# Two-layer graph network: attention message passing, normalisation and expert feed-forward layers

A Trainium2 kernel in raw Bass, and a series of changes to it. Each change is traced through the code, then its result is given.

Python code fills one instruction list per engine in `Queues`; each `op` counts on its engine's semaphore, each `dma` adds 16 to a slot's semaphore, and the returned tokens serve as waits. `Ring` hands out SBUF tiles and PSUM banks together with the tokens that freed them, `pipeline` interleaves generators, and `Q.barrier` makes engines wait for each other's last counts before the arena `AR` is reset. In `gnn`, edge scores are formed from gathers and one-hot matmuls, a forward and a backward segmented scan give each segment's maximum, and ScalarE takes the exponential. The loop `step` then gathers 128 source rows per tile, TensorE sums them per destination in PSUM, and VectorE adds the sums into `Yf` at a block offset read from registers. Dense mixing, routing and expert layers around `gnn` work on the 49 blocks of `X`.

## The inputs

The reference program's inputs, by name, type and shape:

~~~text
x: float32 [6250, 256]
src: int32 [106250]
dst: int32 [106250]
L0_gnn_W: float32 [256, 8, 32]
L0_gnn_att_src: float32 [8, 32]
L0_gnn_att_dst: float32 [8, 32]
L0_gnn_bias: float32 [256]
L0_mix_Wqkv: float32 [768, 256]
L0_mix_ln1_g: float32 [256]
L0_mix_ln1_b: float32 [256]
L0_mix_W1: float32 [256, 256]
L0_mix_b1: float32 [256]
L0_mix_W2: float32 [256, 256]
L0_mix_b2: float32 [256]
L0_mix_ln2_g: float32 [256]
L0_mix_ln2_b: float32 [256]
L0_ffn_router_w: float32 [8, 256]
L0_ffn_w1: float32 [8, 256, 256]
L0_ffn_b1: float32 [8, 256]
L0_ffn_w2: float32 [8, 256, 256]
L0_ffn_b2: float32 [8, 256]
L1_gnn_W1: float32 [4, 64, 256]
L1_gnn_a1: float32 [4, 128]
L1_gnn_W2: float32 [256, 256]
L1_gnn_a2: float32 [512]
L1_mix_W_qkv: float32 [256, 768]
L1_mix_b_qkv: float32 [768]
L1_mix_W_out: float32 [256, 256]
L1_mix_b_out: float32 [256]
L1_ffn_W1: float32 [256, 1024]
L1_ffn_b1: float32 [1024]
L1_ffn_Wg: float32 [1024, 8]
L1_ffn_bg: float32 [8]
L1_ffn_Wd: float32 [8, 1024, 256]
L1_ffn_bd: float32 [8, 256]
~~~

## The kernel

This version passes the check below. Parts that the changes do not touch are left out, as marked.

~~~python
from contextlib import ExitStack
import numpy as np
import concourse.bass as bass
from concourse import mybir
F32 = mybir.dt.float32
I32 = mybir.dt.int32
U32 = mybir.dt.uint32
BF16 = mybir.dt.bfloat16
ALU = mybir.AluOpType
ACT = mybir.ActivationFunctionType
AX = mybir.AxisListType
N = 6250
NB = 49
NP = NB * 128
LAST = N - 48 * 128
E = 106250
NT = 832
NS = NT + 48
NSP = 896
NW = 37
BIG = 1e30
ENGINES = ("sync", "scalar", "vector", "tensor", "gpsimd")
class Queues:
    def __init__(self, nc, ctx):
        self.nc, self.ctx = nc, ctx
        self.q = {e: [] for e in ENGINES}
        self.n_sems = 0
        self.sem = {}
        self.count = {}
        self.dmas = []
        self.phase("p")
    def new_sem(self, name):
        self.n_sems += 1
        return self.ctx.enter_context(self.nc.semaphore(f"{name}_{self.n_sems}"))
    def phase(self, name, engines=ENGINES):
        for e in engines:
            self.sem[e] = self.new_sem(f"{name}_{e}")
            self.count[e] = 0
    def op(self, eng, fns, *waits):
        if not isinstance(fns, (list, tuple)):
            fns = [fns]
        self.count[eng] += 1
        self.q[eng].append(([w for w in waits if w], fns, self.sem[eng], 1))
        return (self.sem[eng], self.count[eng])
    def free(self, eng, fn):
        self.q[eng].append(([], [fn], None, 0))
    def last(self, eng):
        return (self.sem[eng], self.count[eng]) if self.count[eng] else None
    def dma(self, eng, slot, fn, *waits):
        slot.n += 16
        self.q[eng].append(([w for w in waits if w], [fn], slot.sem, 16))
        return (slot.sem, slot.n)
    def barrier(self, name, *slots, pool=True):
        engines = ENGINES if pool else ENGINES[:-1]
        marks = [self.last(e) for e in engines] + [(s.sem, s.n) for s in slots if s.n]
        for e in engines:
            self.q[e].append(([m for m in marks if m], [], None, 0))
        self.phase(name, engines)
    def play(self, eng, e):
        seen = {}
        for waits, fns, sem, inc in self.q[eng]:
            for s, v in waits:
                if seen.get(id(s), 0) < v:
                    e.wait_ge(s, v)
                    seen[id(s)] = v
            for f in fns:
                r = f(e)
            if inc:
                r.then_inc(sem, inc)
class Slot:
    def __init__(self, Q, name):
        self.sem, self.n = Q.new_sem(name), 0
class Ring:
    def __init__(self, aps):
        self.aps, self.i = aps, 0
        self.freed = [() for _ in aps]
    def get(self):
        k = self.i % len(self.aps)
        self.i += 1
        assert self.freed[k] is not None, "a buffer is still in use"
        w, self.freed[k] = self.freed[k], None
        return k, self.aps[k], w
    def free(self, k, *tokens):
        self.freed[k] = tokens
def pipeline(gens):
    gens, live = list(gens), []
    while gens or live:
        if gens:
            live.append(gens.pop(0))
        for g in list(live):
            try:
                next(g)
            except StopIteration:
                live.remove(g)
class Arena:
    def __init__(self, t, size):
        self.t, self.size, self.at = t, size, 0
    def reset(self, at=0):
        self.at = at
    def take(self, *shape, dt=F32):
        n = int(np.prod(shape))
        words = n if dt in (F32, I32, U32) else (n + 1) // 2
        words += words % 2
        assert self.at + words <= self.size, (self.at, words, self.size)
        v = self.t[:, self.at:self.at + words]
        self.at += words
        if dt != F32:
            v = v.bitcast(dt)
        v = v[:, 0:n]
        if len(shape) == 2:
            v = v.rearrange("p (a b) -> p a b", b=shape[1])
        elif len(shape) == 3:
            v = v.rearrange("p (a b c) -> p a b c", b=shape[1], c=shape[2])
        return v
def program(nc, A, out, debug=None):
    ctx = ExitStack()
    with ctx:
        def sb(name, shape, dt=F32):
            return ctx.enter_context(nc.sbuf_tensor(name, shape, dt))
        Q = Queues(nc, ctx)
        op, dma = Q.op, Q.dma
        X = sb("X", [128, NB, 256])
        ART = sb("AR", [128, 33500])
        AR = Arena(ART, 33500)
        ident = sb("ident", [128, 128])
        iota_n = sb("iota_n", [128, 128])
        iota8 = sb("iota8", [128, 8])
        ones = sb("ones", [128, 8])
        hmask = sb("hmask", [128, 132])
        eps = sb("eps", [128, 1])
        REL = sb("REL", [128, NSP])
        SRCI = sb("SRCI", [128, NSP], I32)
        HI = sb("HI", [128, NSP])
        WORDS = sb("WORDS", [1, NW], I32)
        iota_p = sb("iota_p", [128, 1])
        ADS = sb("ADS", [128, NB * 8])
        ASS = sb("ASS", [128, NB])
        AD3 = sb("AD3", [128, NB * 32], BF16)
        AS3 = [sb(f"AS3_{i}", [128, NB], BF16) for i in range(3)]
        FAX = sb("FAX", [128, 392])
        rows4 = sb("rows4", [1, 4, 128])
        MV = sb("MV", [128, NB, 2])
        RS = sb("RS", [128, NB])
        BN = sb("BN", [128, 8, 6])
        banks = [ctx.enter_context(nc.psum_tensor(f"ps{i}", [128, 512], F32)) for i in range(8)]
        def scratch(name, shape, dt=F32):
            return nc.dram_tensor(name, shape, dt, kind="Internal").ap()
        D_se = scratch("D_se", (NT, 128), I32)
        D_de = scratch("D_de", (NT, 128), I32)
        D_b = scratch("D_b", (7, 128), I32)
        D_rel = scratch("D_rel", (NSP, 128), BF16)
        D_lo = scratch("D_lo", (NSP, 128), BF16)
        D_key = scratch("D_key", (NSP * 128 + 2, 1))
        D_h = scratch("D_h", (NP, 256))
        D_as8 = scratch("D_as8", (NP, 8))
        D_z = scratch("D_z", (NP, 256))
        D_as4 = scratch("D_as4", (NP, 4))
        D_z2 = scratch("D_z2", (NP, 256))
        D_as1 = scratch("D_as1", (NP, 1))
        slots = [Slot(Q, f"d{i}") for i in range(12)]
        wslots = [Slot(Q, f"w{i}") for i in range(4)]
        D_xt = scratch("D_xt", (NP, 260))
        D_idx = scratch("D_idx", (NP, 1), I32)
        oslot8 = [Slot(Q, f"o{i}") for i in range(8)]
        ARK = sb("ARK", [128, 256])
        O0 = sb("O0", [128, NB])
        gslots = [Slot(Q, f"g{i}") for i in range(12)]
        def copy_act(o, i):
            return lambda e: e.activation(o, i, ACT.Copy)
        def tt(o, a, b, f):
            return lambda e: e.tensor_tensor(o, a, b, f)
        def ts(o, a, s1, s2, f1, f2=None):
            if f2 is None:
                return lambda e: e.tensor_scalar(o, a, s1, None, f1)
            return lambda e: e.tensor_scalar(o, a, s1, s2, f1, f2)
        def stt(o, a, s, b, f1, f2):
            return lambda e: e.scalar_tensor_tensor(out=o, in0=a, scalar=s, in1=b, op0=f1, op1=f2)
        def rcp(o, i):
            return lambda e: e.reciprocal(o, i)
        def top8(o, i):
            return lambda e: e.max(o, i)
        def top8_at(o, v, i):
            return lambda e: e.max_index(o, v, i)
        def gelu(o, i, b):
            return lambda e: e.activation(o, i, ACT.Gelu, bias=b)
        def cp(o, i):
            return lambda e: e.tensor_copy(o, i)
        def mm(o, l, r, start=True, stop=True):
            return lambda e: e.matmul(o, l, r, start=start, stop=stop)
        def tr(o, i, k=128):
            return lambda e: e.transpose(o, i, ident[0:k, 0:k])
        def chain(*fns):
            t = None
            for f in fns:
                t = op("vector", f, Q.last("vector"))
            return t
        class Loader:
            def __init__(self):
                self.toks = []
            def load(self, o, i):
                s = slots[len(self.toks) % len(slots)]
                self.toks.append(dma("sync", s, lambda e: e.dma_start(o, i), (s.sem, s.n) if s.n else None))
                return self.toks[-1]
        L = Loader()
# ... lines 205 to 209 left out
        AR.reset()
        padi = AR.take(2, 246, dt=I32)
        sval = AR.take(7)
        gi = AR.take(NT, dt=I32)
        gf = AR.take(NT)
        it = AR.take(NT)
# ... lines 216 to 218 left out
        tsf = AR.take(7)
        tsi = AR.take(7, dt=I32)
        bsf = AR.take(7)
        bsi = AR.take(7, dt=I32)
# ... lines 223 to 303 left out
        def stats():
            for b in range(NB):
                op("vector", (lambda b: lambda e: e.bn_stats(BN[:, b % 8, :], X[:, b, :]))(b), Q.last("vector"))
                op("vector", (lambda b: lambda e: e.bn_aggr(MV[:, b, :], BN[:, b % 8, :]))(b), Q.last("vector"))
        def rstd():
            a = op("scalar", lambda e: e.activation(RS[:, :], MV[:, :, 1], ACT.Sqrt, bias=eps[:, 0:1]), Q.last("vector"))
            return op("vector", lambda e: e.reciprocal(RS[:, :], RS[:, :]), a)
        def ring(n, *shape):
            return Ring([AR.take(*shape) for _ in range(n)])
        def xn_of(o, b):
            return ts(o, X[:, b, :], MV[:, b, 0:1], RS[:, b:b + 1], ALU.subtract, ALU.mult)
        def transposed(src_of, dstT, r_x, r_ps, *w):
            toks = [None] * NB
            def one(b):
                k, xt, fw = r_x.get()
                v = op("vector", src_of(b, xt), *fw, *w)
                yield
                kp, ps, fp = r_ps.get()
                pe = op("tensor", [tr(ps[:, 0:128], xt[:, 0:128]), tr(ps[:, 128:256], xt[:, 128:256])], v, *fp)
                r_x.free(k, pe)
                yield
                a = op("scalar", copy_act(dstT[:, :, 128 * b:128 * b + 128], ps[:, 0:256].rearrange("p (k t) -> p k t", k=2)), pe)
                r_ps.free(kp, a)
                toks[b] = a
            pipeline(one(b) for b in range(NB))
            return toks
        def att_columns(WA, base, W_view, a_src, a_dst, H, L):
            D = 256 // H
            tmp = AR.take(256)
            wb = AR.take(2, 256)
            t = [L.load(wb[:, 0, :], a_src.partition_broadcast(128)), L.load(wb[:, 1, :], a_dst.partition_broadcast(128))]
            r = None
            for k in range(2):
                for n in range(2):
                    op("vector", tt(tmp[:, :], W_view[:, k, 0:256], wb[:, n, :], ALU.mult), *L.toks, Q.last("vector"))
                    r = chain((lambda k, n: lambda e: e.tensor_reduce(WA[:, k, base + n * H:base + (n + 1) * H], tmp[:, :].rearrange("p (h d) -> p h d", h=H), AX.X, ALU.add))(k, n))
            return r
        def tables(XT, toks, WA, H, D_row, D_as, ADS, r_o, r_ps, wslots, *w):
            def one(b):
                kp, ps, fp = r_ps.get()
                pe = op("tensor", [mm(ps[:, 0:256 + 2 * H], XT[:, k, 128 * b:128 * b + 128], WA[:, k, 0:256 + 2 * H], k == 0, k == 1) for k in range(2)], toks[b], *w, *fp)
                yield
                ko, o, fo = r_o.get()
                a = op("scalar", [copy_act(o[:, 0:256 + H], ps[:, 0:256 + H]), copy_act(ADS[:, b * H:b * H + H], ps[:, 256 + H:256 + 2 * H])], pe, *fo)
                r_ps.free(kp, a)
                yield
                s = wslots[b % len(wslots)]
                rows = slice(128 * b, 128 * b + 128)
                t = [dma("sync", s, lambda e: e.dma_start(D_row[rows, :], o[:, 0:256]), a),
                     dma("sync", s, lambda e: e.dma_start(D_as[rows, :], o[:, 256:256 + H]), a)]
                r_o.free(ko, t[-1])
            pipeline(one(b) for b in range(NB))
        def ln_tile(src, dst, g, bb, sm, *w):
            op("vector", lambda e: e.bn_stats(sm[:, 0:6], src), *w, Q.last("vector"))
            v = chain(lambda e: e.bn_aggr(sm[:, 6:8], sm[:, 0:6]))
            yield v
            a = op("scalar", lambda e: e.activation(sm[:, 8:9], sm[:, 7:8], ACT.Sqrt, bias=eps[:, 0:1]), v)
            yield a
            op("vector", lambda e: e.reciprocal(sm[:, 9:10], sm[:, 8:9]), a)
            v = chain(ts(dst, src, sm[:, 6:7], sm[:, 9:10], ALU.subtract, ALU.mult),
                      tt(dst, dst, g, ALU.mult), tt(dst, dst, bb, ALU.add))
            yield v
        regs = {}
        def block_of(e, name, s, scale, words=None, most=48):
            words = WORDS if words is None else words
            if name not in regs:
                regs[name] = [e.alloc_register(f"{name}_{r}") for r in ("at", "word", "bit")]
            at_, word, bit = regs[name]
            if s == 0:
                e.reg_mov(at_, 0)
            if s % 24 == 0:
                e.reg_load(word, words[0:1, s // 24:s // 24 + 1])
                if scale in (4, 16, 32):
                    e.reg_alu(word, word, scale.bit_length() - 1, ALU.logical_shift_left)
            if scale in (4, 16, 32):
                e.reg_alu(bit, word, scale, ALU.bitwise_and)
                e.reg_alu(word, word, 1, ALU.logical_shift_right)
            else:
                e.reg_alu(bit, word, 1, ALU.bitwise_and)
                e.reg_alu(word, word, 1, ALU.logical_shift_right)
                e.reg_mul(bit, bit, scale)
            e.reg_add(at_, at_, bit)
            return e.snap(at_, min_val=0, max_val=most * scale)
        EDGE = ART[:, 26332:33500]
        def split3(x, parts, tmp, *w):
            v = op("vector", cp(parts[0], x), *w)
            v = chain(tt(tmp, x, parts[0], ALU.subtract), cp(parts[1], tmp), tt(tmp, tmp, parts[1], ALU.subtract), cp(parts[2], tmp))
            return v
        def place(H, C, J, s):
            return EDGE[:, (s % J * C + s // J) * H:(s % J * C + s // J + 1) * H]
        def gather_scores(H, C, J, D_as):
            toks = []
            for n in range(NSP):
                s = n % C * J + n // C
                g = gslots[n % 12]
                t = dma("gpsimd", g, (lambda s: lambda e: e.indirect_dma_start(
                    out=place(H, C, J, s), out_offset=None, in_=D_as,
                    in_offset=bass.IndirectOffsetOnAxis(ap=SRCI[:, s:s + 1], axis=0)))(s), (g.sem, g.n) if g.n else None)
                toks.append(t)
            return toks
        def onehots(D_t, r_b, r_t, slot0, use, count=NSP // 8):
            def one(q):
                kb, rb, fb = r_b.get()
                sl = slots[slot0 + q % len(r_b.aps)]
                w = dma("sync", sl, lambda e: e.dma_start(rb, D_t[8 * q:8 * q + 8, :].rearrange("s e -> (s e)").partition_broadcast(128)), *fb, (sl.sem, sl.n))
                yield
                kt, st, ft = r_t.get()
                v = op("vector", ts(st, rb, iota_p[:, 0:1], None, ALU.is_equal), w, *ft)
                r_b.free(kb, v)
                yield
                for i in range(8):
                    pe = use(8 * q + i, st[:, 128 * i:128 * i + 128], v)
                r_t.free(kt, pe)
            pipeline(one(q) for q in range(count))
        BY_ROW = 432
        def gnn(H, C, J, slope, D_row, name, gathered):
            W = J * 128
            assert C * H == 128 and C * J == NSP
            YW = 256 + H
            TS = {8: 32, 4: 16, 1: 4}[H]
            AR.reset()
            SC = AR.take(7168)
            B2 = AR.take(7170)
            ADV = SC[:, 0:NSP * H] if H > 1 else SC[:, 1024:1024 + NSP]
            FA = AR.take(7168, dt=BF16)
            FB = AR.take(7168, dt=BF16)
            r_b = Ring([AR.take(1024, dt=BF16) for _ in range(5)])
            r_t = Ring([AR.take(1024, dt=BF16) for _ in range(4)])
            SC, B2w, FA, FB = SC[:, 0:W], B2[:, 0:W], FA[:, 0:W], FB[:, 0:W]
            B1 = EDGE[:, 0:W]
            E1 = EDGE[:, 0:NSP * H]
            sm = AR.take(8)
            row = rows4
            ad_by_chunk = ADV.rearrange("p (j c h) -> p c j h", j=J, h=H)
            by_chunk = E1.rearrange("p (j c h) -> p c j h", j=J, h=H)
            KW = B2[:, 0:W + 2]
            win = bass.AP(D_key.tensor, D_key.offset, [[W, C], [0, H], [1, W + 2]])
            wk = dma("sync", slots[10], lambda e: e.dma_start(KW, win))
            parts = AD3[:, 0:NB * TS].rearrange("p (b n) -> p b n", n=TS)
            split3(ADS[:, 0:NB * H].rearrange("p (b h) -> p b h", h=H), [parts[:, :, n * H:n * H + H] for n in range(3)],
                   FAX[:, 0:NB * H].rearrange("p (b h) -> p b h", h=H))
            if H == 1:
                split3(ASS[:, :], [t[:, :] for t in AS3], FAX[:, 0:NB], Q.last("vector"))
            op("vector", tt(FA, KW[:, 1:W + 1], KW[:, 0:W], ALU.is_equal), wk)
            v = op("vector", tt(FB, KW[:, 1:W + 1], KW[:, 2:W + 2], ALU.is_equal))
            for F in (FA, FB):
                op("vector", ts(F, F, -1.0, BIG, ALU.add, ALU.mult), v)
            ASV = None
            if H == 1:
                ASV = SC
                mk = FAX
                r_p = Ring(banks[2:6])
                box = {}
                def use(s, st, v):
                    if s % 8 == 0:
                        box["k"], box["ps"], box["w"] = r_p.get()
                    ps = box["ps"]
                    pe = op("tensor", [mm(ps[:, 49 * (s % 8):49 * (s % 8) + 49], st, AS3[n][:, :], n == 0, n == 2) for n in range(3)], v, *box["w"])
                    if s % 8 == 7:
                        op("vector", tt(mk[:, :].rearrange("p (s b) -> p s b", b=49), iota_n[:, 0:49].unsqueeze(1).to_broadcast([128, 8, 49]),
                                        HI[:, s - 7:s + 1].unsqueeze(2).to_broadcast([128, 8, 49]), ALU.is_equal), Q.last("vector"))
                        op("vector", tt(mk[:, :], mk[:, :], ps[:, 0:392], ALU.mult), pe, Q.last("vector"))
                        v = chain((lambda s: lambda e: e.tensor_reduce(ASV[:, s - 7:s + 1], mk[:, :].rearrange("p (s b) -> p s b", b=49), AX.X, ALU.add))(s))
                        r_p.free(box["k"], v)
                    return pe
                gathered = []
                for s in range(BY_ROW, NSP):
                    g = gslots[s % 12]
                    gathered.append(dma("gpsimd", g, (lambda s: lambda e: e.indirect_dma_start(
                        out=ASV[:, s:s + 1], out_offset=None, in_=D_as1,
                        in_offset=bass.IndirectOffsetOnAxis(ap=SRCI[:, s:s + 1], axis=0)))(s), (g.sem, g.n) if g.n else None))
                onehots(D_lo, r_b, r_t, 0, use, BY_ROW // 8)
            r_p = Ring(banks[0:2])
            acc_ = {}
            PER = 112 // H
            def use2(s, st, v):
                i = s % PER
                if i == 0:
                    acc_["k"], acc_["ps"], acc_["w"] = r_p.get()
                ps = acc_["ps"]
                box = []
                if s < NS:
                    Q.free("tensor", lambda e: box.append(block_of(e, "pe", s, TS)))
                def f(e):
                    return e.matmul(ps[:, 3 * H * i:3 * H * i + 3 * H], st, AD3[:, bass.ds(box[0], 3 * H)] if s < NS else AD3[:, 48 * TS:48 * TS + 3 * H],
                                    start=True, stop=True)
                pe = op("tensor", f, v, *acc_["w"])
                if i == PER - 1:
                    c, j = (s + 1 - PER) // J, (s + 1 - PER) % J
                    if PER <= J:
                        o, q = ad_by_chunk[:, c, j:j + PER, :], ps[:, 0:336].rearrange("p (s t h) -> p s h t", t=3, h=H)
                    else:
                        o, q = ad_by_chunk[:, c:c + PER // J, :, 0], ps[:, 0:336].rearrange("p (c j t) -> p c j t", j=J, t=3)
                    a_ = op("vector", lambda e: e.tensor_reduce(o, q, AX.X, ALU.add), pe)
                    r_p.free(acc_["k"], a_)
                return pe
            onehots(D_rel, r_b, r_t, 5, use2)
            if H == 1:
                v = op("vector", tt(by_chunk[:, :, :, 0], ad_by_chunk[:, :, :, 0], ASV[:, 0:NSP].rearrange("p (c j) -> p c j", j=J), ALU.add), Q.last("vector"), *gathered[-12:])
            rp = Ring(banks[2:6])
            ad_done = Q.last("vector")
            for j0 in range(0, J, 4):
                nj = min(4, J - j0)
                c = slice(128 * j0, 128 * (j0 + nj))
                if H > 1:
                    v = op("vector", tt(E1[:, c], E1[:, c], ADV[:, c], ALU.add), ad_done, *gathered[(j0 + nj) * C - 12:(j0 + nj) * C])
                v = op("vector", stt(E1[:, c], E1[:, c], slope, E1[:, c], ALU.mult, ALU.max), v)
                kp, ps, fp = rp.get()
                pe = op("tensor", [tr(ps[:, 128 * i:128 * i + 128], E1[:, 128 * (j0 + i):128 * (j0 + i) + 128]) for i in range(nj)], v, *fp)
                a = op("scalar", copy_act(SC[:, c], ps[:, 0:128 * nj]), pe, v)
                rp.free(kp, a)
            def segscan(o, x, F, rev):
                d = (lambda ap: ap[:, ::-1]) if rev else (lambda ap: ap)
                end = 0 if rev else W - 1
                scan = lambda init: (lambda e: e.tensor_tensor_scan(d(o), d(F), d(x), init, ALU.add, ALU.max))
                v = chain(lambda e: e.tensor_reduce(sm[:, 1:2], F, AX.X, ALU.min))
                op("vector", scan(-BIG), v, Q.last("scalar"))
                v = chain(cp(sm[:, 0:1], o[:, end:end + 1]))
# ... lines 522 to 528 left out
                v = chain(lambda e: e.tensor_tensor_scan(d(r(2)), d(r(1)), d(r(0)), -BIG, ALU.add, ALU.max),
                          cp(ch[:, :, 0:C - 1], hc[:, :, 1:C]) if rev else cp(ch[:, :, 1:C], hc[:, :, 0:C - 1]))
                pe = op("tensor", mm(banks[7][:, 256:257], row[0:1, 3, :], ones[0:1, 0:1]), v)
                op("vector", cp(sm[:, 2:3], banks[7][:, 256:257]), pe)
                return chain(scan(sm[:, 2:3]))
            segscan(B1, SC, FA, False)
            segscan(B2w, B1, FB, True)
            v = chain(tt(SC, SC, B2w, ALU.subtract))
            a = op("scalar", lambda e: e.activation(SC, SC, ACT.Exp), v)
            for j0 in range(0, J, 4):
                nj = min(4, J - j0)
                kp, ps, fp = rp.get()
                pe = op("tensor", [tr(ps[:, 128 * i:128 * i + 128], SC[:, 128 * (j0 + i):128 * (j0 + i) + 128]) for i in range(nj)], a, *fp)
                a2 = op("scalar", copy_act(E1[:, 128 * j0:128 * (j0 + nj)], ps[:, 0:128 * nj]), pe)
                rp.free(kp, a2)
            Q.barrier(name + "b", *slots, *gslots)
            AR.reset()
            Yf = AR.take(NB * YW)
            G = ring(10, YW if H == 1 else 256)
            M = ring(4, YW)
            S = ring(4, 128)
            rp = Ring(banks[0:8])
            if H == 1:
                op("vector", [(lambda g: lambda e: e.memset(g[:, 256:257], 1.0))(g) for g in G.aps])
            filled = Q.last("vector")
            state = {"y": op("vector", lambda e: e.memset(Yf, 0.0))}
            def step(s):
                kg, gt, fg = G.get()
                sl = gslots[s % 10]
                gk = dma("gpsimd", sl, lambda e: e.indirect_dma_start(
                    out=gt[:, 0:256], out_offset=None, in_=D_row,
                    in_offset=bass.IndirectOffsetOnAxis(ap=SRCI[:, s:s + 1], axis=0)), *fg)
                for _ in range(6):
                    yield
                kS, st, fS = S.get()
                ee = place(H, C, J, s)
                if H == 1:
                    w = v = op("vector", ts(st[:, :], iota_n[:, :], REL[:, s:s + 1], ee, ALU.is_equal, ALU.mult), *fS)
                    mt, w = gt, gk
                else:
                    kM, mt, fM = M.get()
                    op("vector", ts(st[:, :], iota_n[:, :], REL[:, s:s + 1], None, ALU.is_equal), *fS)
                    w = op("scalar", copy_act(mt[:, 256:YW], ee), *fM)
                    v = op("vector", tt(mt[:, 0:256].rearrange("p (h d) -> p h d", h=H), gt[:, :].rearrange("p (h d) -> p h d", h=H),
                                            ee.unsqueeze(2).to_broadcast([128, H, 256 // H]), ALU.mult), gk, *fM)
                    G.free(kg, v)
                kp, ps, fp = rp.get()
                pe = op("tensor", mm(ps[:, 0:YW], st[:, :], mt[:, :]), v, w, filled, *fp)
                S.free(kS, pe)
                if H == 1:
                    G.free(kg, pe)
                else:
                    M.free(kM, pe)
                for _ in range(4):
                    yield
                box = []
                Q.free("vector", lambda e: box.append(block_of(e, "dve", s, YW)))
                def add(e):
                    o = Yf[:, bass.ds(box[0], YW)]
                    return e.tensor_tensor(o, ps[:, 0:YW], o, ALU.add)
                v = op("vector", add, pe, state["y"])
                state["y"] = v
                rp.free(kp, v)
            pipeline(step(s) for s in range(NS))
            Y = Yf.rearrange("p (b n) -> p b n", b=NB)
            den = AR.take(NB, H)
            v = chain(ts(den[:, :, :], Y[:, :, 256:YW], 1e-16, None, ALU.add), rcp(den[:, :, :], den[:, :, :]))
            for b in range(NB):
                v2 = op("vector", tt(Y[:, b, 0:256].rearrange("p (h d) -> p h d", h=H), Y[:, b, 0:256].rearrange("p (h d) -> p h d", h=H),
                                     den[:, b, :].unsqueeze(2).to_broadcast([128, H, 256 // H]), ALU.mult), v)
            Q.barrier(name + "c", *gslots)
            return Y[:, :, 0:256]
        rstd()
        AR.reset()
        XT = AR.take(2, NP)
        WA = AR.take(2, 272)
# ... lines 605 to 609 left out
        KVB = AR.take(2, 132)
        L = Loader()
# ... lines 612 to 630 left out
        def kv_tile(b):
            K = 128 if b < 48 else LAST
# ... lines 633 to 666 left out
        def mix0_group(b0, nb):
# ... lines 668 to 710 left out
            for i in range(nb):
                x1 = x1s[i][1]
                kp, ps, fp = rp.get()
                pe = op("tensor", [tr(ps[:, 0:128], x1[:, 0:128]), tr(ps[:, 128:256], x1[:, 128:256])], v, *fp)
                a = op("scalar", copy_act(x1T[:, :, 128 * i:128 * i + 128], ps[:, 0:256].rearrange("p (k t) -> p k t", k=2)), pe, *fT)
                rp.free(kp, a)
            kh, hT, fh = rhT.get()
            for m in range(2):
                kp, ps, fp = rp.get()
                pe = op("tensor", [mm(ps[:, 0:w], W1[:, k, 128 * m:128 * m + 128], x1T[:, k, 0:w], k == 0, k == 1) for k in range(2)], a, *fp)
                a2 = op("scalar", (lambda m, ps: lambda e: e.activation(hT[:, m, 0:w], ps[:, 0:w], ACT.Gelu, bias=b1c[:, m:m + 1]))(m, ps), pe, *fh)
                rp.free(kp, a2)
            rx1T.free(kT, pe)
            sms = []
            for i in range(nb):
                k1, x1 = x1s[i]
                kp, ps, fp = rp.get()
                pe = op("tensor", [mm(ps[:, 0:256], hT[:, k, 128 * i:128 * i + 128], W2[:, k, :], k == 0, k == 1) for k in range(2)], a2, *fp)
                op("vector", tt(x1[:, :], x1[:, :], bcs[:, 2, :], ALU.add), a)
                v = op("vector", tt(x1[:, :], x1[:, :], ps[:, 0:256], ALU.add), pe, Q.last("vector"))
# ... lines 731 to 733 left out
                next(gen)
                sms.append((ks, gen))
            rhT.free(kh, pe)
            for _, g in sms:
                next(g)
            for i, (ks, g) in enumerate(sms):
                k1, x1 = x1s[i]
                v = next(g)
                rsm.free(ks, v)
                v = chain(tt(X[:, b0 + i, :], X[:, b0 + i, :], x1[:, :], ALU.add))
                r1.free(k1, v)
        for b0, nb in groups:
            mix0_group(b0, nb)
        Q.barrier("gnn0", pool=False)
        Y = gnn(8, 16, 56, 0.2, D_h, "g0", gathered)
        AR.reset(NB * 264)
        bg = AR.take(256)
        L = Loader()
        t = L.load(bg[:, :], A["L0_gnn_bias"].partition_broadcast(128))
        for b in range(NB):
            op("vector", tt(Y[:, b, :], Y[:, b, :], bg[:, :], ALU.add), t)
            chain(stt(X[:, b, :], Y[:, b, :], 0.0, X[:, b, :], ALU.max, ALU.add))
        v = Q.last("vector")
        if debug is not None and debug == 0:
# ... lines 758 to 762 left out
        RW = AR.take(2, 8)
# ... lines 764 to 766 left out
        XT = AR.take(2, NP)
        OUT = AR.take(4, 256)
        L = Loader()
# ... lines 770 to 776 left out
        COMB = AR.take(NB, 8)
# ... lines 778 to 780 left out
        def softmax8(ps, s_, pe, *w):
            v = op("vector", lambda e: e.tensor_reduce(s_[:, 8:9], ps, AX.X, ALU.max), pe, *w)
            v = chain(ts(s_[:, 9:10], s_[:, 8:9], -1.0, None, ALU.mult))
            a = op("scalar", lambda e: e.activation(s_[:, 0:8], ps, ACT.Exp, bias=s_[:, 9:10], accum_out=s_[:, 10:11]), v)
            op("vector", lambda e: e.reciprocal(s_[:, 11:12], s_[:, 10:11]), a)
            return chain(ts(s_[:, 0:8], s_[:, 0:8], s_[:, 11:12], None, ALU.mult)), a
        def route(b):
            kp, ps, fp = rp.get()
            pe = op("tensor", [mm(ps[:, 0:8], XT[:, k, 128 * b:128 * b + 128], RW[:, k, :], k == 0, k == 1) for k in range(2)], toks[b], *L.toks, *fp)
            yield
            k, s_, fs = sm.get()
# ... lines 792 to 803 left out
            sm.free(k, v)
        pipeline(route(b) for b in range(NB))
        Q.barrier("ffn0b", *slots)
        rp = Ring(banks[0:8])
        def base(b):
# ... lines 809 to 811 left out
            kc, c_, fc = rc.get()
            a = op("scalar", copy_act(c_[0:8, :], ps[0:8, 0:128]), pe, *fc)
            rp.free(kp, a)
            kp, ps, fp = rp.get()
            pe = op("tensor", mm(ps[:, 0:256], c_[0:8, :], b2e[0:8, :]), a, *fp)
            rc.free(kc, pe)
            yield
            kx, x_, fx = rx.get()
            v = op("vector", xn_of(x_[:, :], b), *fx)
            op("vector", tt(x_[:, :], x_[:, :], ps[:, 0:256], ALU.add), pe, v)
            v = chain(tt(X[:, b, :], X[:, b, :], x_[:, :], ALU.add))
            rp.free(kp, v)
            rx.free(kx, v)
        pipeline(base(b) for b in range(NB))
        Q.barrier("ffn0c")
        rp = Ring(banks[0:8])
        for e_ in range(8):
            k1, w1, f1 = W1e.get()
            k2, w2, f2 = W2e.get()
            s1, s2 = wslots[e_ % 2], wslots[2 + e_ % 2]
            t1 = dma("sync", s1, (lambda e_, w1: lambda e: e.dma_start(w1[:, :, :], A["L0_ffn_w1"][e_].rearrange("(k p) n -> p k n", p=128)))(e_, w1), *f1, (s1.sem, s1.n))
            t2 = dma("sync", s2, (lambda e_, w2: lambda e: e.dma_start(w2[:, :, :], A["L0_ffn_w2"][e_].rearrange("(k p) n -> p k n", p=128)))(e_, w2), *f2, (s2.sem, s2.n))
            def group(b0, nb, e_=e_, w1=w1, w2=w2, t1=t1, t2=t2):
                w = 128 * nb
                kh, h, fh = rh.get()
                for m in range(2):
                    kp, ps, fp = rp.get()
                    pe = op("tensor", [mm(ps[:, 0:w], w1[:, k, 128 * m:128 * m + 128], XT[:, k, 128 * b0:128 * b0 + w], k == 0, k == 1) for k in range(2)], t1, *fp)
                    a = op("scalar", (lambda m, ps: lambda e: e.activation(h[:, m, 0:w], ps[:, 0:w], ACT.Gelu, bias=b1e[:, e_, m:m + 1]))(m, ps), pe, *fh)
                    rp.free(kp, a)
                yield
                for i in range(nb):
                    b = b0 + i
                    kp, ps, fp = rp.get()
                    pe = op("tensor", [mm(ps[:, 0:256], h[:, k, 128 * i:128 * i + 128], w2[:, k, :], k == 0, k == 1) for k in range(2)], a, t2, *fp)
                    v = op("vector", stt(X[:, b, :], ps[:, 0:256], COMB[:, b, e_:e_ + 1], X[:, b, :], ALU.mult, ALU.add), pe)
                    rp.free(kp, v)
                rh.free(kh, pe)
            pipeline(group(b0, nb) for b0, nb in groups)
            W1e.free(k1, Q.last("tensor"))
            W2e.free(k2, Q.last("tensor"))
# ... lines 853 to 860 left out
        XT = AR.take(2, NP)
        WA = AR.take(2, 264)
# ... lines 863 to 866 left out
        L = Loader()
# ... lines 868 to 872 left out
        KV = AR.take(2, 256)
# ... lines 874 to 885 left out
        def centered_square(kv, sq, sm, v, b):
            v = op("vector", lambda e: e.tensor_reduce(sm[:, 0:1], kv[:, 0:256], AX.X, ALU.add), v)
            v = chain(ts(sm[:, 0:1], sm[:, 0:1], -1.0 / 256, None, ALU.mult))
            a = op("scalar", lambda e: e.activation(sq[:, 0:256], kv[:, 0:256], ACT.Square, bias=sm[:, 0:1], accum_out=sm[:, 1:2]), v)
            op("vector", ts(sm[:, 2:3], sm[:, 1:2], 1e-7, None, ALU.add), a)
            return chain(lambda e: e.reciprocal(sm[:, 3:4], sm[:, 2:3]), ts(sq[:, 0:256], sq[:, 0:256], sm[:, 3:4], None, ALU.mult))
        def kv1(b):
            K = 128 if b < 48 else LAST
# ... lines 894 to 971 left out
        Y = gnn(4, 32, 28, 0.01, D_z, "g1", gathered)
        AR.reset(NB * 260)
        WA = AR.take(2, 258)
        L = Loader()
# ... lines 976 to 982 left out
        def z2_tile(b):
            k1, u, f1 = t1.get()
            v = op("vector", ts(u[:, :], Y[:, b, :], 0.0, None, ALU.min), *f1, wa)
            a = op("scalar", lambda e: e.activation(u[:, :], u[:, :], ACT.Exp), v)
            yield
            k2, h, f2 = t2.get()
            op("vector", ts(u[:, :], u[:, :], -1.0, None, ALU.add), a)
            v = op("vector", stt(h[:, :], Y[:, b, :], 0.0, u[:, :], ALU.max, ALU.add), Q.last("vector"), *f2)
            t1.free(k1, v)
            kp, ps, fp = rp.get()
            pe = op("tensor", [tr(ps[:, 0:128], h[:, 0:128]), tr(ps[:, 128:256], h[:, 128:256])], v, *fp)
            t2.free(k2, pe)
            yield
            kt, hT, ft = tT.get()
            a = op("scalar", copy_act(hT[:, :, :], ps[:, 0:256].rearrange("p (k t) -> p k t", k=2)), pe, *ft)
            rp.free(kp, a)
            kp, ps, fp = rp.get()
            pe = op("tensor", [mm(ps[:, 0:258], hT[:, k, :], WA[:, k, :], k == 0, k == 1) for k in range(2)], a, *fp)
            tT.free(kt, pe)
            yield
            ko, o, fo = ro.get()
            a = op("scalar", [copy_act(o[:, 0:256], ps[:, 0:256]), copy_act(ASS[:, b:b + 1], ps[:, 256:257]), copy_act(ADS[:, b:b + 1], ps[:, 257:258])], pe, *fo)
            rp.free(kp, a)
            s = wslots[b % 4]
            rows = slice(128 * b, 128 * b + 128)
            t = [dma("sync", s, lambda e: e.dma_start(D_z2[rows, :], o[:, 0:256]), a),
                 dma("sync", s, lambda e: e.dma_start(D_as1[rows, :], ASS[:, b:b + 1]), a)]
            ro.free(ko, t[-1])
        pipeline(z2_tile(b) for b in range(NB))
        Q.barrier("gnn2", *slots, *wslots)
        Y = gnn(1, 128, 7, 0.01, D_z2, "g2", ())
        for b in range(NB):
            op("vector", tt(X[:, b, :], X[:, b, :], Y[:, b, :], ALU.add))
        if debug is not None and debug == 2:
            return finish(nc, ctx, Q, X, out, slots)
        Q.op("vector", lambda e: e.memset(BN[:, 0, 0:1], 0.0), Q.last("vector"))
# ... lines 1019 to 1022 left out
        NE = NB + 7
        NG = NE // 4
# ... lines 1025 to 1030 left out
        L = Loader()
# ... lines 1032 to 1035 left out
        LD = [dma("sync", wslots[0], lambda e: e.dma_start(bd[0:1, :], A["L1_ffn_bd"].rearrange("e n -> (e n)").unsqueeze(0)), (wslots[0].sem, wslots[0].n))]
        wxt = dma("sync", wslots[1], lambda e: e.dma_start(D_xt[:, 0:256].rearrange("(b p) f -> p b f", p=128), X[:, :, :]), (wslots[1].sem, wslots[1].n))
        for e_ in range(8):
            LD.append(dma("sync", wslots[2 + e_ % 2], (lambda e_: lambda e: e.dma_start(Wd[:, :, 256 * e_:256 * e_ + 256], A["L1_ffn_Wd"][e_].rearrange("(m p) n -> p m n", p=128)))(e_),
                          (wslots[2 + e_ % 2].sem, wslots[2 + e_ % 2].n)))
        mark = AR.at
        rxt = ring(2, 2, 512)
# ... lines 1043 to 1099 left out
        O, PF, BS = AR.take(NB, 8), AR.take(NB, 8), AR.take(8, NB)
        CUM, TE = AR.take(8 * NB), AR.take(8, NB)
# ... lines 1102 to 1111 left out
        IDG = AR.take(NE, dt=I32)
        assert AR.at <= 33500
        wpw = dma("sync", slots[0], lambda e: e.dma_start(pw1[0:1, :], A["pow2"][0:72].unsqueeze(0)), (slots[0].sem, slots[0].n))
        IT = dict(allow_small_or_imprecise_dtypes=True)
# ... lines 1116 to 1119 left out
        EI = aux[:, :, 3]
# ... lines 1121 to 1140 left out
        END = CUM[:, :].rearrange("p (e b) -> p e b", b=NB)[:, 0:7, NB - 1]
# ... lines 1142 to 1173 left out
        XA = Arena(X[:, :, :].rearrange("p b f -> p (b f)"), NB * 256)
# ... lines 1175 to 1184 left out
        def ffn1(q):
# ... lines 1186 to 1212 left out
            for i in range(4):
# ... lines 1214 to 1217 left out
                kp, ps, fp = rp.get()
                def bias_mm(e, ps=ps, box=box):
                    return e.matmul(ps[:, 0:256], orow1[0:1, :], bd[0:1, bass.ds(box[0], 256)], start=True, stop=False)
                def e_mm(m, i=i, ps=ps, box=box):
                    return lambda e: e.matmul(ps[:, 0:256], h[:, m, 128 * i:128 * i + 128], Wd[:, m, bass.ds(box[0], 256)], start=False, stop=(m == 7))
                pe = op("tensor", [bias_mm] + [e_mm(m) for m in range(8)], a2, vo, *fp)
# ... lines 1224 to 1251 left out
    def _(e):
        Q.play("sync", e)
    @block.scalar
    def _(e):
        Q.play("scalar", e)
    @block.vector
    def _(e):
        Q.play("vector", e)
    @block.tensor
    def _(e):
        Q.play("tensor", e)
    @block.gpsimd
    def _(e):
        Q.play("gpsimd", e)
def kernel(debug=None, **inputs):
# ... lines 1267 to 1290 left out
    for k, v in arrays.items():
        v = _np.ascontiguousarray(v)
        fed[f"in_{k}"] = v
        args[k] = nc.dram_tensor(f"in_{k}", v.shape, _mybir.dt.from_np(v.dtype), kind="ExternalInput").ap()
    out = nc.dram_tensor("out_0", (N, 256), _mybir.dt.float32, kind="ExternalOutput").ap()
# ... lines 1296 to 1299 left out
~~~

## The check

Each version is built for the chip and then run in the instruction-level simulator with its race detector on. The run must end, and the outputs must be finite and agree with the reference within bounds. A version can fail by a data race (a PSUM bank conflict among them), a semaphore race, a deadlock, NaN or inf, wrong values, a read of memory that it has not written, or a refusal by the build. The simulator fills memory that was never written with NaN and refuses most reads of bytes that still belong to an earlier tile.

## Change 1, to the kernel above

~~~diff
--- before.py
+++ after.py
@@ -544,13 +544,10 @@
             Q.barrier(name + "b", *slots, *gslots)
             AR.reset()
             Yf = AR.take(NB * YW)
-            G = ring(10, YW if H == 1 else 256)
-            M = ring(4, YW)
+            G = ring(10, 256)
+            M = ring(4, 256)
             S = ring(4, 128)
             rp = Ring(banks[0:8])
-            if H == 1:
-                op("vector", [(lambda g: lambda e: e.memset(g[:, 256:257], 1.0))(g) for g in G.aps])
-            filled = Q.last("vector")
             state = {"y": op("vector", lambda e: e.memset(Yf, 0.0))}
             def step(s):
                 kg, gt, fg = G.get()
@@ -564,16 +561,16 @@
                 ee = place(H, C, J, s)
                 if H == 1:
                     w = v = op("vector", ts(st[:, :], iota_n[:, :], REL[:, s:s + 1], ee, ALU.is_equal, ALU.mult), *fS)
-                    mt, w = gt, gk
+                    mt, w, sums = gt, gk, ones[:, 0:1]
                 else:
                     kM, mt, fM = M.get()
                     op("vector", ts(st[:, :], iota_n[:, :], REL[:, s:s + 1], None, ALU.is_equal), *fS)
-                    w = op("scalar", copy_act(mt[:, 256:YW], ee), *fM)
-                    v = op("vector", tt(mt[:, 0:256].rearrange("p (h d) -> p h d", h=H), gt[:, :].rearrange("p (h d) -> p h d", h=H),
+                    w = v = op("vector", tt(mt[:, :].rearrange("p (h d) -> p h d", h=H), gt[:, :].rearrange("p (h d) -> p h d", h=H),
                                             ee.unsqueeze(2).to_broadcast([128, H, 256 // H]), ALU.mult), gk, *fM)
                     G.free(kg, v)
+                    sums = ee
                 kp, ps, fp = rp.get()
-                pe = op("tensor", mm(ps[:, 0:YW], st[:, :], mt[:, :]), v, w, filled, *fp)
+                pe = op("tensor", [mm(ps[:, 0:256], st[:, :], mt[:, :]), mm(ps[:, 256:YW], st[:, :], sums)], v, w, *fp)
                 S.free(kS, pe)
                 if H == 1:
                     G.free(kg, pe)
~~~

The change narrows the `G` and `M` tiles to 256 columns, drops the filled and copied extra columns, and writes `ps[:, 256:YW]` by a second matmul from `ones` or `ee`. Two things are to be checked: whether the second `start=True` matmul leaves the results in `ps[:, 0:256]` intact, and whether `sums` is fully written and ordered before the TensorE read without `filled`.

Both matmuls of one `op` target the same bank, first `ps[:, 0:256]`, then `ps[:, 256:YW]`, with `YW` at 264, 260 or 257, so the columns are disjoint and within 512. Each is a whole group, `start=True, stop=True`. By the Trainium skill, "PSUM — Partial Sum Buffer", such a start clears written-bits over the bank, not data, and matmuls complete in program order. Every matmul of `step` has a start, so none of them relies on the cleared bits of columns 0 to 255; `add` waits for `pe`, which the second matmul increments.

For `H` of 8 and 4, `sums` is `ee`, inside `EDGE`, which begins at column 26332 of `ART`; with `H` = 8 the rings end at 12936 + 2560 + 1024 + 512 = 17032. ScalarE wrote `E1` before `Q.barrier(name + "b", *slots, *gslots)`, where TensorE waits for ScalarE's last count.

For `H == 1`, `ones` is its own [128, 8] tile outside `ART`, and `segscan` already reads its element `ones[0:1, 0:1]` on TensorE before that barrier; the line that fills the tile is among those left out. `filled` covered only column 256 of `G`, which is gone.

Verdict: it passes the check.

Result: the version passed the check.

## Change 2, to the kernel above

~~~diff
--- before.py
+++ after.py
@@ -556,7 +556,7 @@
                 kg, gt, fg = G.get()
                 sl = gslots[s % 10]
                 gk = dma("gpsimd", sl, lambda e: e.indirect_dma_start(
-                    out=gt[:, 0:256], out_offset=None, in_=D_row,
+                    out=gt[:, :], out_offset=None, in_=D_row,
                     in_offset=bass.IndirectOffsetOnAxis(ap=SRCI[:, s:s + 1], axis=0)), *fg)
                 for _ in range(6):
                     yield
@@ -564,7 +564,7 @@
                 ee = place(H, C, J, s)
                 if H == 1:
                     w = v = op("vector", ts(st[:, :], iota_n[:, :], REL[:, s:s + 1], ee, ALU.is_equal, ALU.mult), *fS)
-                    mt, w = gt, gk
+                    mt, w, sums = gt, gk, ones[:, 0:1]
                 else:
                     kM, mt, fM = M.get()
                     op("vector", ts(st[:, :], iota_n[:, :], REL[:, s:s + 1], None, ALU.is_equal), *fS)
~~~

The change makes the row gather in `step` name the whole tile `gt[:, :]` as its destination and sets an additional local, `sums`, when `H == 1`. Two things are to be checked: whether `gt` has the width of a `D_row` row for every `H`, and whether `gt[:, 256:257]` still holds 1.0 when the matmul reads `mt` for `H == 1`.

`G = ring(10, YW if H == 1 else 256)` gives tiles of 256 columns for `H` of 8 and 4, where `gt[:, :]` is the same slice as `gt[:, 0:256]`. In the third call `H` is 1 and `YW` is 257, while a row of `D_z2` has 256 elements, so the gather's destination now includes column 256.

That column is set by the ten `memset(g[:, 256:257], 1.0)` on VectorE, queued after `Q.barrier(name + "b", *slots, *gslots)`. Their token `filled` goes only to the TensorE `op`. The gather waits on `*fg`, and for the first ten tiles `freed` is still `()`. Pool's last wait is the barrier, whose VectorE mark was taken before the memsets were queued. At `s` = 0 the gather and the memset of the first tile therefore both write column 256 with no order between them.

There is a second fault: the gather overwrites the 1.0 that makes `ps[:, 256:257]` a sum of weights, and nothing reads `sums`. The race is met first, at the gather, before any output is compared.

Verdict: it fails with a data race.

Result: the version failed with a data race.

~~~text
RaceCondition: Single-core race (core 0)
WRITE(AR) without proper synchronization with prior op WRITE(AR) which is DVE instruction #10349, but this WRITE is only synchronized with DVE instructions through #10348. The current op is SDMA packets on SWDGE queue 0 (qPoolDynamic) engines 0,1,2,3,4,5,6,7,8,9,10,11,12,13,14,15 (#4030 on engine 0).
Prior Instruction I-48266 : DVE Memset wait:S[gnn2_tensor_116]>=1336 out=[dt.float32@AR_set+12850:[[33500, 128], [1, 1]]] mode=Const constant=1065353216 
Current Instruction I-124755 :  PL DMACopy out=[dt.float32@AR_set+12594:[[33500, 128], [1, 257]]] in=[dt.float32@D_z2_set:[[256, 6272], [1, 256]], dt.int32@SRCI_set:[[896, 128], [1, 1]], R[Pool_last_index_124753]] queue=qPoolDynamic mode=Copy oob_is_err=True cce_op=AluOpType.bypass single_packet=False ant_dge_precooked=False  update:S[g0_30]+=16
~~~

## Change 3, to the kernel above

~~~diff
--- before.py
+++ after.py
@@ -818,7 +818,7 @@
             yield
             kx, x_, fx = rx.get()
             v = op("vector", xn_of(x_[:, :], b), *fx)
-            op("vector", tt(x_[:, :], x_[:, :], ps[:, 0:256], ALU.add), pe, v)
+            chain(tt(x_[:, :], x_[:, :], ps[:, 0:256], ALU.add)) if False else op("vector", tt(x_[:, :], x_[:, :], ps[:, 0:256], ALU.add), pe, v)
             v = chain(tt(X[:, b, :], X[:, b, :], x_[:, :], ALU.add))
             rp.free(kp, v)
             rx.free(kx, v)
@@ -1005,8 +1005,7 @@
             rp.free(kp, a)
             s = wslots[b % 4]
             rows = slice(128 * b, 128 * b + 128)
-            t = [dma("sync", s, lambda e: e.dma_start(D_z2[rows, :], o[:, 0:256]), a),
-                 dma("sync", s, lambda e: e.dma_start(D_as1[rows, :], ASS[:, b:b + 1]), a)]
+            t = [dma("sync", s, lambda e: e.dma_start(D_z2[rows, :], o[:, 0:256]), a)]
             ro.free(ko, t[-1])
         pipeline(z2_tile(b) for b in range(NB))
         Q.barrier("gnn2", *slots, *wslots)
~~~

The change wraps one add in `base` in a conditional expression that selects the same `op` call, and removes the store of `ASS` to `D_as1` from `z2_tile`. Two things are to be checked: whether `D_as1` holds every score that `gnn` gathers from it, and whether the token passed to `ro.free` still covers every DMA read of `o`.

`D_as1` is an internal DRAM tensor of `NP` = 6272 rows, and `e.dma_start(D_as1[rows, :], ASS[:, b:b + 1])` filled it, 128 rows for each of 49 blocks. In the printed lines the scores appear in `ASS` only in `z2_tile`, from `ps[:, 256:257]`. After that come the barrier `"gnn2"` and `gnn(1, 128, 7, 0.01, D_z2, "g2", ())`, whose lines up to the gathers are all printed, and none of those lines stores `ASS` to DRAM.

With `H == 1`, the one-hots form columns 0 to 431 of `ASV` from `AS3`, a split of `ASS` in SBUF, and these are right. `range(BY_ROW, NSP)` still gathers 464 columns, 432 to 895, with `in_=D_as1`. The first, at `s` = 432, already reads rows that were never written, which the simulator holds as NaN.

`t[-1]` is now the token of the `D_z2` store, the only DMA that reads `o`, so `ro.free` still covers that read. The conditional on `False` evaluates only the original `op` with `pe, v`. The break is the gather from `D_as1`.

Verdict: it produces NaN or inf.

Result: the version produced NaN or inf.

~~~text
NonfiniteError: D_as1 has 128 nan elements, 100% of the runs that the gather moves
~~~

## Change 4, to the kernel above

~~~diff
--- before.py
+++ after.py
@@ -415,8 +415,8 @@
                     pe = use(8 * q + i, st[:, 128 * i:128 * i + 128], v)
                 r_t.free(kt, pe)
             pipeline(one(q) for q in range(count))
-        BY_ROW = 432
-        def gnn(H, C, J, slope, D_row, name, gathered):
+        BY_ROW = 544
+        def gnn(H, C, J, slope, D_row, name, gathered, ahead=None):
             W = J * 128
             assert C * H == 128 and C * J == NSP
             YW = 256 + H
~~~

The change raises `BY_ROW` from 432 to 544, which moves 112 columns of `ASV` from gathers to one-hot matmuls, and gives `gnn` an unused argument `ahead`. Two things are to be checked: whether the one-hot groups and the gathers together write each column of `ASV` exactly once, and whether `gathered[-12:]` still covers every outstanding gather before `ASV` is added.

`BY_ROW // 8` is 68, so `onehots` calls `use` for `s` = 0 to 543. 544 is a multiple of 8, so each group ends at `s % 8 == 7`, writes its eight columns `ASV[:, s - 7:s + 1]` and frees its bank. The gathers run over `range(BY_ROW, NSP)`, columns 544 to 895: 68 * 8 + 352 = 896, with no overlap and no gap. The moved columns keep their value: `D_lo` and `HI` are declared with `NSP` rows and columns, though the lines that fill them are left out, and the mask on `HI` picks from the sum of the `AS3` parts the entry of `ASS` that `D_as1` stores for that node.

Gather `s` uses `gslots[s % 12]` and waits for `(g.sem, g.n)`, the count before its own 16, so each semaphore has one gather in flight. The last twelve, `s` = 884 to 895, have remainders 8 to 11 and then 0 to 7: every slot once, each with its final count. The add waits for these twelve and for `Q.last("vector")`, which follows the last one-hot reduction. `ahead` defaults to `None`, and the diff adds no line that reads it.

Verdict: it passes the check.

Result: the version passed the check.
